# A change to a kernel

A Trainium2 kernel in raw Bass. Each change is traced through the code before it is run; then its result is given, and at the end why.

## The inputs

From the reference program:

~~~python
kernel_name = 'mk_gnn_resnorm_d4_gnn_r32_e96ee6'
~~~

The reference program's inputs, by name, type and shape:

~~~text
x: float32 [625, 512]
src: int32 [20000]
dst: int32 [20000]
edge_attr_64: float32 [20000, 64]
edge_type_10: int32 [20000]
edge_type_8: int32 [20000]
edge_weight: float32 [20000]
L0_gnn_W_self: float32 [512, 512]
L0_gnn_b_self: float32 [512]
L0_gnn_W_rel: float32 [16, 512, 512]
L0_gnn_b_rel: float32 [16, 512]
L1_gnn_U: float32 [512, 64]
L1_gnn_s: float32 [64]
L1_gnn_Vt: float32 [64, 512]
L1_gnn_bias: float32 [512]
L2_gnn_W_e: float32 [64, 512]
L2_gnn_b_e: float32 [512]
L2_gnn_W1: float32 [512, 1024]
L2_gnn_b1: float32 [1024]
L2_gnn_g1: float32 [1024]
L2_gnn_beta1: float32 [1024]
L2_gnn_W2: float32 [1024, 512]
L2_gnn_b2: float32 [512]
L2_gnn_g2: float32 [512]
L2_gnn_beta2: float32 [512]
L2_gnn_eps: float32 []
L3_gnn_Wq: float32 [2, 512, 512]
L3_gnn_bq: float32 [2, 512]
L3_gnn_Wk: float32 [2, 512, 512]
L3_gnn_bk: float32 [2, 512]
L3_gnn_Wv: float32 [2, 512, 512]
L3_gnn_bv: float32 [2, 512]
L3_gnn_Ws: float32 [2, 512, 512]
L3_gnn_bs: float32 [2, 512]
L3_gnn_W1: float32 [512, 1024]
L3_gnn_b1: float32 [1024]
L3_gnn_W2: float32 [1024, 512]
L3_gnn_b2: float32 [512]
L3_gnn_ln_g: float32 [512]
L3_gnn_ln_b: float32 [512]
~~~

## The kernel

This version passes the check below. Parts that the changes do not touch are left out, as marked.

~~~python
from contextlib import ExitStack
import concourse.bass as bass
from concourse import mybir
F32 = mybir.dt.float32
F16 = mybir.dt.float16
FR = mybir.dt.float32r
I32 = mybir.dt.int32
U16 = mybir.dt.uint16
ALU = mybir.AluOpType
ACT = mybir.ActivationFunctionType
X = mybir.AxisListType.X
ds = bass.ds
P = 128
N = 625
T = 125
NT = N // T
NP = N + 1
D = 512
# ... lines 19 to 22 left out
G = NT * R
GC = 5
TC = R * GC
CH = G * GC
assert CH * P >= E + G * (P - 1)
STEP = 8
CHX = CH + STEP
EA = 64
ROW = EA + 4
SRC, DSTL, WGT, SRCI = EA, EA + 1, EA + 2, EA + 3
RANK = 64
HEADS, HD = 8, 64
# ... lines 35 to 46 left out
AHEAD = 3
TURN_AHEAD = AHEAD + 1
PIECES = 16
def done(c):
    return c + 1 + CREDIT
def program(nc, x, src, dst, edge_attr, edge_type, edge_weight, p0, p1, p2, p3, out):
    with ExitStack() as ctx:
        def sb(name, shape, dt=F32):
            return ctx.enter_context(nc.sbuf_tensor(name, shape, dt))
        def sem(name):
            return ctx.enter_context(nc.semaphore(name))
        table = nc.dram_tensor("sorted_rows", (P * CHX, ROW), F32, kind="Internal").ap()
        xb_rows = nc.dram_tensor("x_plus_b_e", (N, D), F32, kind="Internal").ap()
# ... lines 60 to 74 left out
        xN = place("xN", [P, NT, D])
        xT_at = last[0]
        xT = place("xT", [P, KD * N])
# ... lines 78 to 88 left out
        group = place("group", [1, CH], I32)
        tile_of = place("tile_of", [1, CH], I32)
# ... lines 91 to 97 left out
        w_lo = place("w_lo", [P, CH])
        w_hi = place("w_hi", [P, CH], FR)
        PS = ctx.enter_context(nc.psum_tensor("PS", [P, 8, 512], F32))
        xTk = xT[:, :].rearrange("p (k n) -> p k n", n=N)
        identT = ident[0:T, 0:T]
        def view(tensor, at, shape, parts=P):
# ... lines 104 to 116 left out
        past = view(arena, 0, [CH, G], 1)
# ... lines 118 to 123 left out
        group_no = xT[:, 0:G]
        chunk_no = xT[0:1, G:G + CH]
        group_f = xT[0:1, G + CH:G + 2 * CH]
        before = xT[0:T, 600:600 + T]
        ones_m = xT[0:T, 800:800 + P]
        pad = view(wadj, 0, [CHX // PIECES, ROW])
        crowded = xT[:, 950:951]
        slots_f = xT[:, 960:960 + G]
        sorted_rows = view(annex, 0, [CH, ROW])
# ... lines 133 to 147 left out
        h_hi = [place("h_hi_out", [T, NT, D], FR, h_out_at), place("h_hi_in", [T, NT, D], FR, upper_at)]
        h_lo = [place("h_lo_out", [T, NT, D], FR, h_out_at + NT * D),
                place("h_lo_in", [T, NT, D], FR, upper_at + NT * D)]
        h = [view(arena, upper_at - arena_at + (2 + n) * NT * D, [NT, D], T) for n in range(2)]
        h_bias = [view(arena, upper_at - arena_at + 4 * NT * D + n * D, [D], T) for n in range(2)]
# ... lines 153 to 161 left out
        be_row = view(arena, 6000, [D], T)
        xb = view(arena, 6600, [NT, D], T)
        ln_pairs = view(arena, 20000, [NT * N], T)
        row_buf = view(xT, 0, [STEP, ROW])
# ... lines 166 to 168 left out
        zero_w = view(arena, 19620, [T])
# ... lines 170 to 177 left out
        w_e = view(annex, 4 * KD * D, [D])
        w_e_hi = place("w_e_hi", [P, D], FR, annex_at + 9216)
        w_e_lo = place("w_e_lo", [P, D], FR, annex_at + 9728)
        attr2 = place("attr2", [P, 4, 2 * EA], FR, annex_at + 10240)
# ... lines 182 to 190 left out
        q_t = [view(arena, n * KD * N, [KD, N]) for n in range(2)]
        k_t = view(arena, 2 * KD * N, [KD, N])
        val_at = 3 * KD * N
        val = view(arena, val_at, [NT, HEADS * P], T)
# ... lines 195 to 204 left out
        enc = view(wadj, 0, [NT, D], T)
        rest = view(annex, 10880, [NT, D], T)
        with_bias = rest
# ... lines 208 to 261 left out
        h_in = [sem(f"h_in_{side}") for side in ("out", "in")]
        h_biased = [sem(f"h_biased_{side}") for side in ("out", "in")]
        h_hi_ready = [sem(f"h_hi_ready_{side}") for side in ("out", "in")]
        h_split = [sem(f"h_split_{side}") for side in ("out", "in")]
        h_used = [sem(f"h_used_{side}") for side in ("out", "in")]
# ... lines 267 to 279 left out
        xb_ready = sem("xb_ready")
        xb_stored = sem("xb_stored")
# ... lines 282 to 284 left out
        w_e_in = sem("w_e_in")
        w_e_ready = sem("w_e_ready")
# ... lines 287 to 294 left out
        msg_ready = sem("msg_ready")
        agg_psum = sem("agg_psum")
        agg_added = sem("agg_added")
        tile_psum = sem("tile_psum")
        tile_added = sem("tile_added")
        agg_ready = sem("agg_ready")
        h_ready = sem("h_ready")
        z_psum = sem("z_psum")
        z_out = sem("z_out")
        bn_var = sem("bn_var")
        bn_dev = sem("bn_dev")
        bn_ready = sem("bn_ready")
        act_out = sem("act_out")
        back_psum = sem("back_psum")
# ... lines 309 to 314 stand in the diff
        vs_out = sem("vs_out")
        w_used = sem("w_used")
        score_psum = sem("score_psum")
        top_ready = sem("top_ready")
        score_out = sem("score_out")
        probs_out = sem("probs_out")
        turn_psum = sem("turn_psum")
        turn_out = sem("turn_out")
        mixed_part = sem("mixed_part")
        pair_out = sem("pair_out")
        heads_psum = sem("heads_psum")
        tile_out = sem("tile_out")
        o_step = sem("o_step")
# ... lines 328 to 337 left out
        def sync_sort(sp):
            for tile_to, row in ((src_i, src), (dst_i, dst), (typ_i, edge_type), (wgt, edge_weight)):
                sp.dma_start(tile_to, row.rearrange("(p c) -> p c", p=T)).then_inc(edges_in, 16)
            sp.dma_start(xN[0:T, :, :], x.rearrange("(t p) d -> p t d", p=T)).then_inc(x_in, 16)
            sp.dma_start(mat[0], p0["W_self"]).then_inc(mat_in[0], 16)
            sp.dma_start(mat[1], p0["W_rel"][0]).then_inc(mat_in[1], 16)
            sp.dma_start(rows[:, :, 0:EA], edge_attr.rearrange("(p c) e -> p c e", p=T)).then_inc(attr_in, 16)
# ... lines 345 to 364 left out
                    load_matrix(pair * 2 + 4 + j, j)
                    store(pair * 2 + 2 + j)
            load_matrix(PRODUCTS - 1, 0)
            for i in range(PRODUCTS - 3, PRODUCTS):
                store(i)
            sp.wait_ge(scattered, 16 * EC)
            sp.wait_ge(product_stored, 16 * (PRODUCTS + 1))
            with sp.Fori(0, NT) as t:
                sp.wait_ge(sorted_in, t * 16 + 16)
                sp.dma_start(annex[:, ds(t * TC * ROW, TC * ROW)],
                             table_p[:, ds(t * TC * ROW, TC * ROW)]).then_inc(sorted_in, 16)
        def sync_l0(sp):
            def load(side, row, bias):
# ... lines 378 to 389 stand in the diff
            with sp.If(is_packed):
                relations(R)
        def split_rest(eng, unit, i, j):
            for k in range(KD):
                eng.wait_ge(mat_hi_ready, i * KD + k + 1)
                unit.tensor_tensor(mat_lo[:, k, :], mat[j][:, k, :], mat_hi[:, k, :].bitcast(F32),
                                  ALU.subtract).then_inc(mat_lo_ready, 1)
        def pool_sort(pool):
            g = nc.gpsimd
            g.iota(node_f[:, :], pattern=[[1, NP]], base=0, channel_multiplier=0,
                   allow_small_or_imprecise_dtypes=True).then_inc(consts, 1)
            g.iota(group_no, pattern=[[1, G]], base=0, channel_multiplier=0,
                   allow_small_or_imprecise_dtypes=True).then_inc(consts, 1)
            g.iota(chunk_no, pattern=[[1, CH]], base=0, channel_multiplier=0,
# ... lines 404 to 435 left out
        def pe_sort(pe):
            pe.wait_ge(consts, 6)
            pe.wait_ge(x_in, 16)
            transposes(xN)
            pe.wait_ge(x_split, 1)
            multiply(pe, 0, 0, first=True)
# ... lines 442 to 452 left out
        def multiply(pe, i, j, first=False):
            for k in range(KD):
                pe.wait_ge(mat_lo_ready, i * KD + k + 1)
                for t in range(NT):
                    if k == 0:
                        if not first:
# ... lines 459 to 488 left out
        def pe_count_packed(pe):
            mm = nc.tensor.matmul
            pe.sem_inc(counted, CREDIT)
            with pe.Fori(0, CH // 2) as step:
                for j in range(2):
                    c = step * 2 + j
                    pe.wait_ge(onehots, done(c))
                    pe.wait_ge(added, done(c - 2))
                    for at, n in HALVES_P:
                        mm(PS[0:T, 2 * j + at // 512, 0:n], hot_dst[:, j, 0:T], hot_src[:, j, at:at + n],
                           start=True, stop=True)
                    for part in (hot_hi, hot_lo):
                        for at, n in HALVES_P:
                            ins = mm(PS[0:T, 4 + 2 * j + at // 512, 0:n], part[:, j, 0:T], hot_src[:, j, at:at + n],
                                     start=(part is hot_hi), stop=(part is hot_lo))
                    ins.then_inc(counted, 1)
# ... lines 505 to 512 stand in the diff
            mm.then_inc(h_used[1], 1)
            def relations(first):
                with pe.Fori(0, R) as r:
                    q = first + r
                    pe.wait_ge(here_ready, q + 1)
                    block_ = 0
                    for u, n in enumerate(TURNS):
                        if u >= 3:
                            if u % 2:
                                pe.wait_ge(out_act, q * 4 + (u - 3) // 2 + 1)
                            else:
                                pe.wait_ge(out_dve, q * 3 + (u - 3) // 2 + 1)
                        for i in range(n):
                            st, t = divmod(block_, NT)
                            block_ += 1
                            mm = t_.transpose(PS[0:T, 5 + u % 3, i * T2:(i + 1) * T2].bitcast(FR),
# ... lines 529 to 539 stand in the diff
                                    mm = t_.matmul(PS[0:T, t, :], edges, part[:, k, :], start=False,
                                                   stop=(k == NT - 1 and part is h_lo[side]), skip_group_check=True)
                        mm.then_inc(h_used[side], 1)
                pe.wait_ge(h_used[1], first + R + 1)
            relations(0)
            is_packed = pe.value_load(packed[0:1, 0:1], min_val=0, max_val=1)
            with pe.If(is_packed):
                relations(R)
            pe.sem_inc(acc_done, 1)
        def act_turn(act, turn, to):
            for b in range(NT):
                act.wait_ge(xt_psum, NT * turn + b + 1)
                nc.scalar.copy(to[:, b * 4 * T:(b + 1) * 4 * T], PS[:, b, 0:4 * T]).then_inc(xt_ready, 1)
# ... lines 553 to 555 left out
        def act_products(act):
            for b in range(NT):
                act.wait_ge(xt_psum, b + 1)
                nc.scalar.copy(x_hi[:, b * 4 * T:(b + 1) * 4 * T], PS[:, b, 0:4 * T]).then_inc(xt_ready, 1)
            def out_(i, j):
                for t in range(NT):
# ... lines 562 to 564 left out
                    nc.scalar.copy(product[:, t, :], PS[0:T, bank_of(j, t), :]).then_inc(product_out, 1)
            def parts(i, j, ks):
                for k in ks:
# ... lines 568 to 573 left out
                    nc.scalar.copy(mat_hi[:, k, :], mat[j][:, k, :]).then_inc(mat_hi_ready, 1)
# ... lines 575 to 577 left out
            for k in range(KD):
                nc.scalar.copy(mat_hi[:, k, :], mat[0][:, k, :]).then_inc(mat_hi_ready, 1)
# ... lines 580 to 586 left out
        def act_count(act):
            act.sem_inc(counts_out, 2)
            w_hi_f = w_hi[:, :].bitcast(F32)
            with act.Fori(0, NT) as t:
                def counts_to_sbuf(r):
                    act.wait_ge(chunk_done, done(t * TC + (r + 1) * GC - 1))
                    nc.scalar.copy(counts[0:T, ds((t * R + r) * N, N)], two_banks(r % 2 * 2, T)).then_inc(counts_out, 1)
                act.wait_ge(weights_ready, t + 1)
                for i in range(TC):
                    c = t * TC + i
                    act.wait_ge(hot_made, c + 1)
                    act.wait_ge(chunk_done, done(c - 4))
                    for part, w in ((hot_hi, w_hi_f), (hot_lo, w_lo)):
                        ins = nc.scalar.activation(part[:, i % 4, 0:T], hot_dst[:, i % 4, 0:T].bitcast(F32), ACT.Copy,
                                                   scale=w[:, ds(c, 1)])
                    ins.then_inc(hot_scaled, 1)
                    if i % GC == 2 and i > GC:
                        counts_to_sbuf(i // GC - 1)
# ... lines 605 to 614 stand in the diff
                by_rel = counts[0:T, :].rearrange("p (t r n) -> p t r n", t=NT, r=R)
                nc.scalar.copy(here[0:T, :, :], by_rel[:, :, ds(r, 1), :].rearrange("p t a n -> p t (a n)")
                               ).then_inc(here_rounded if rest else here_ready, 1)
            def turn(q, r, rest, more):
                for u in range(0, 7, 2):
                    act.wait_ge(scratch, q * 7 + u + 1)
                    if u == 0:
                        act.wait_ge(h_used[1], q + 1)
                    nc.scalar.copy(turned_blocks(u), PS[0:T, 5 + u % 3, 0:TURNS[u] * T2]).then_inc(out_act, 1)
                rounded(1, q + 1)
                if more:
                    stage(q + 1, r + 1, rest)
                    rounded(0, q + 1)
            def relations(first, rest):
                stage(first, 0, rest)
                rounded(0, first)
                with act.Fori(0, R - 1) as r:
                    turn(first + r, r, rest, True)
                turn(first + R - 1, R - 1, rest, False)
# ... lines 634 to 645 left out
        def link(dve, ins):
            v_steps[0] += 1
            ins.then_inc(v_step, 1)
            dve.wait_ge(v_step, v_steps[0])
        def dve_sort(dve):
            v = nc.vector
            def step(ins):
                link(dve, ins)
# ... lines 654 to 671 left out
            for b in range(NT):
                at = slice(b * 4 * T, (b + 1) * 4 * T)
                ins = v.tensor_tensor(x_lo[:, at], PS[:, b, 0:4 * T], x_hi[:, at].bitcast(F32), ALU.subtract)
# ... lines 675 to 688 left out
            step(v.tensor_tensor(start, upto, chunks_f, ALU.subtract))
# ... lines 690 to 694 left out
            step(v.tensor_tensor(start, start, slots_f, ALU.subtract))
# ... lines 696 to 719 left out
        def split_weights(dve, t):
# ... lines 721 to 726 left out
            v.tensor_tensor(w_lo[:, at], weight, w_hi[:, at].bitcast(F32), ALU.subtract).then_inc(weights_ready, 1)
# ... lines 728 to 730 left out
        def dve_count(dve):
            v = nc.vector
            dve.sem_inc(weights_out, 1)
            with dve.Fori(0, NT) as t:
                split_weights(dve, t)
                for i in range(TC):
                    c = t * TC + i
                    dve.wait_ge(chunk_done, done(c - 4))
                    v.tensor_scalar(hot_dst[:, i % 4, 0:T], node_f[:, 0:T], column(c, DSTL), None, ALU.is_equal)
                    v.tensor_scalar(hot_src[:, i % 4, :], node_f[:, :], column(c, SRC), None, ALU.is_equal).then_inc(hot_made, 1)
                dve.wait_ge(chunk_done, done(t * TC + TC - 1))
# ... lines 742 to 744 left out
        def dve_count_packed(dve):
# ... lines 746 to 753 left out
            step(v.tensor_tensor(past, upto[0:1, :].unsqueeze(1).broadcast_to([1, CH, G]),
                                 chunk_no.unsqueeze(2).broadcast_to([1, CH, G]), ALU.is_le))
# ... lines 756 to 769 left out
            def add(c, j):
                g = dve.value_load(group[0:1, ds(c, 1)], min_val=0, max_val=G - 1)
                t = dve.value_load(tile_of[0:1, ds(c, 1)], min_val=0, max_val=NT - 1)
                dve.wait_ge(counted, done(c))
                dve.wait_ge(added, done(c - 1))
# ... lines 775 to 779 left out
            with dve.Fori(0, CH // 2 - 1) as s_:
# ... lines 781 to 783 left out
            one_hots(CH - 1, 1)
            add(CH - 2, 0)
            add(CH - 1, 1)
            dve.wait_ge(added, done(CH - 1))
        def dve_norm(dve, turn, scale_row=None, shift_row=None, enc_tiles=None, store=False):
            v = nc.vector
            for t in range(NT):
                ins = v.bn_stats(stat[0:T, t, :], xN[0:T, t, :])
            link(dve, ins)
            for t in range(NT):
                ins = v.bn_aggr(mv[0:T, t, :], stat[0:T, t, :])
            link(dve, ins)
            v.tensor_scalar(rstd[0:T, :], mv[0:T, :, 1:2].rearrange("p t a -> p (t a)"), EPS, None,
                            ALU.add).then_inc(var_ready, 1)
            if scale_row is not None:
                for t in range(NT):
                    ins = v.scalar_tensor_tensor(out=xN[0:T, t, :], in0=xN[0:T, t, :], scalar=mv[0:T, t, 0:1],
                                                 in1=scale_row[0:T, :], op0=ALU.subtract, op1=ALU.mult)
                link(dve, ins)
            dve.wait_ge(sd_ready, turn + 1)
            link(dve, v.reciprocal(rstd[0:T, :], sd[0:T, :]))
            for t in range(NT):
                if scale_row is not None:
                    shift = enc_tiles[:, t, :] if shift_row is None else shift_row[0:T, :]
                    ins = v.scalar_tensor_tensor(out=xN[0:T, t, :], in0=xN[0:T, t, :], scalar=rstd[0:T, t:t + 1],
                                                 in1=shift, op0=ALU.mult, op1=ALU.add)
                else:
                    ins = v.tensor_scalar(xN[0:T, t, :], xN[0:T, t, :], mv[0:T, t, 0:1], rstd[0:T, t:t + 1],
                                          ALU.subtract, ALU.mult)
# ... lines 813 to 817 left out
        def over_tiles(row):
            return row[0:T, :].unsqueeze(1).broadcast_to([T, NT, D])
        def dve_relu_and_add(dve, bias):
            v = nc.vector
            for t in range(NT):
                ins = v.tensor_tensor(sums[:, t, :], PS[0:T, t, :], bias[0:T, :], ALU.add)
            link(dve, ins)
            for t in range(NT):
                ins = v.scalar_tensor_tensor(out=xN[0:T, t, :], in0=sums[:, t, :], scalar=0.0, in1=xN[0:T, t, :],
                                             op0=ALU.max, op1=ALU.add)
            link(dve, ins)
        def dve_l0(dve):
            v = nc.vector
# ... lines 831 to 840 stand in the diff
                    by_rel = counts[0:T, :].rearrange("p (t r n) -> p t r n", t=NT, r=R)
                    v.tensor_tensor(here[0:T, :, :], by_rel[:, :, ds(r, 1), :].rearrange("p t a n -> p t (a n)"),
                                    here[0:T, :, :].bitcast(F32), ALU.subtract).then_inc(here_ready, 1)
                dve.wait_ge(here_ready, q + 1)
                v.tensor_tensor(pairs_t, pairs_t, here[0:T, :, :].bitcast(F32), ALU.add).then_inc(here_added, 1)
            def turn(q, r, rest, more):
                for u in range(1, 7, 2):
                    dve.wait_ge(scratch, q * 7 + u + 1)
                    if u == 1:
                        dve.wait_ge(h_used[1], q + 1)
                    v.tensor_copy(turned_blocks(u), PS[0:T, 5 + u % 3, 0:TURNS[u] * T2]).then_inc(out_dve, 1)
                split(1, q + 1)
                if more:
# ... lines 854 to 861 stand in the diff
            split(1, 0)
            dve.wait_ge(zeroed, 1)
            relations(0, False)
            is_packed = dve.value_load(packed[0:1, 0:1], min_val=0, max_val=1)
            with dve.If(is_packed):
                relations(R, True)
            dve.wait_ge(acc_done, 1)
            for t in range(NT):
                ins = v.scalar_tensor_tensor(out=xN[0:T, t, :], in0=PS[0:T, t, :], scalar=0.0, in1=xN[0:T, t, :],
                                             op0=ALU.max, op1=ALU.add)
            link(dve, ins)
            dve_norm(dve, 0)
        def sync_l1(sp):
# ... lines 875 to 879 left out
            load_rows(sp, be_row, p2["b_e"], p1_in, T)
        def pe_l1(pe):
            t_ = nc.tensor
            pe.wait_ge(x_ready, 1)
            transposes(xN)
# ... lines 885 to 887 left out
                for k in range(KD):
                    mm = t_.matmul(PS[0:T, 5, t * RANK:(t + 1) * RANK], xTk[:, k, t * T:(t + 1) * T], u_w[:, k, :],
                                   start=(k == 0), stop=(k == KD - 1))
            mm.then_inc(support_psum, 1)
            pe.wait_ge(support_ready, 1)
            for h, (at, n) in enumerate(HALVES):
                for t in range(NT):
                    mm = t_.matmul(PS[0:RANK, 6 + h, 0:n], support[:, t, :], wadj_t[:, t, at:at + n],
                                   start=(t == 0), stop=(t == NT - 1))
            mm.then_inc(mixed_psum, 1)
            pe.wait_ge(mixed_ready, 1)
            for t in range(NT):
# ... lines 900 to 908 stand in the diff
            ins.then_inc(mixed_ready, 1)
            act_deviation(act, 1)
        def dve_l1(dve):
            v = nc.vector
            link(dve, v.tensor_reduce(has_in[0:T, :], pairs_t, X, ALU.max))
            v.tensor_scalar(has_in[0:T, :], has_in[0:T, :], 1.0, None, ALU.min)
            link(dve, v.tensor_scalar(ln_pairs, pairs[0:T, :], 1.0, None, ALU.max))
            v.tensor_scalar(pairs[0:T, :], pairs[0:T, :], 0.0, FAR, ALU.is_equal, ALU.mult).then_inc(clipped, 1)
            dve.wait_ge(p1_in, 16 * 5)
            dve.wait_ge(support_psum, 1)
            v.tensor_tensor(support, PS[0:T, 5, 0:NT * RANK].rearrange("p (t n) -> p t n", n=RANK),
                            s_row.unsqueeze(1).broadcast_to([T, NT, RANK]), ALU.mult).then_inc(support_ready, 1)
            dve.wait_ge(logs_ready, 1)
# ... lines 922 to 931 stand in the diff
            for to, what in ((w1, "W1"), (w2, "W2"), (b1_c, "b1"), (g1_c, "g1"), (beta1_c, "beta1"),
# ... lines 933 to 940 stand in the diff
                sp.wait_ge(msg_sum, done(c - 7))
                sp.dma_start(row_buf[:, 2 * pair:2 * pair + 2, :].rearrange("p c e -> p (c e)"),
                             table_p[:, ds(c * ROW, 2 * ROW)]).then_inc(rows_in[pair], 16)
            with sp.Fori(0, CH // STEP) as step:
                for pair in range(STEP // 2):
                    load_pair(step * STEP + 2 * pair, pair)
            for pair in range(3):
                load_pair(CH + 2 * pair, pair)
        def rows_there(eng, c, j):
# ... lines 950 to 956 stand in the diff
                pool.sem_inc(pool_tick, 1)
                g.indirect_dma_start(out=x_src[:, j, :], out_offset=None, in_=xb_rows,
                                     in_offset=bass.IndirectOffsetOnAxis(
                                         ap=row_buf[:, j, SRCI:SRCI + 1].bitcast(I32), axis=0)
                                     ).then_inc(src_in[j], 16)
            with pool.Fori(0, CH // STEP) as step:
                for j in range(STEP):
# ... lines 964 to 969 stand in the diff
            t_ = nc.tensor
            pe.sem_inc(attr_psum, CREDIT)
            pe.sem_inc(edge_psum, CREDIT)
            pe.sem_inc(agg_psum, CREDIT)
            pe.wait_ge(p2_in, 16 * 9)
            pe.wait_ge(x_ready, 2)
            def turn_attr(c, j):
                pe.wait_ge(attr_lo, done(c - j % 2 + 1))
                pe.wait_ge(attr_out, done(c - 2))
                t_.transpose(PS[:, j % 2, 0:P].bitcast(FR), attr2[:, j % 4, :], ident_r[:, :]).then_inc(attr_psum, 1)
            def edge_product(c, j):
                pe.wait_ge(attr_out, done(c))
                pe.wait_ge(msg_sum, done(c - 4))
                t_.matmul(PS[:, edge_bank(j), :], attr_t[:, j % 4, :], w_e_hi[:, :], start=True, stop=False)
                t_.matmul(PS[:, edge_bank(j), :], attr_t[:, j % 4, :], w_e_lo[:, :], start=False, stop=True
                          ).then_inc(edge_psum, 1)
            def sum_messages(c, j, bank, alone):
                pe.wait_ge(hot_ready, done(c))
                if j % 2 == 0:
                    pe.wait_ge(msg_ready, done(c))
                    ins = t_.matmul(PS[0:T, bank, :], hot_dst2[:, j % 4, 0:T].bitcast(F32), msg[:, j // 2 % 2, :], start=alone, stop=alone,
                                    skip_group_check=True)
                else:
                    pe.wait_ge(msg_split, done(c))
# ... lines 994 to 998 left out
            def sum_by_dst(c, j):
                pe.wait_ge(agg_added, done(c - 2))
# ... lines 1001 to 1003 left out
            def zero_bank(first):
                return t_.matmul(PS[0:T, 4, :], zero_w, node_f[:, 0:D], start=first, stop=not first, skip_group_check=True)
            def steps(n, first, sum_):
                with pe.Fori(0, n) as step:
                    c0 = first + step * STEP
                    for j in range(STEP):
                        edge_product(c0 + j + AHEAD, (j + AHEAD) % STEP)
                        turn_attr(c0 + j + TURN_AHEAD, (j + TURN_AHEAD) % STEP)
                        sum_(c0 + j, j)
            pe.wait_ge(w_e_ready, 1)
            for c in range(TURN_AHEAD):
                turn_attr(c, c)
            for c in range(AHEAD):
                edge_product(c, c)
            is_packed = pe.value_load(packed[0:1, 0:1], min_val=0, max_val=1)
            with pe.If(is_packed):
                steps(CH // STEP, 0, sum_by_dst)
# ... lines 1021 to 1026 left out
            pe.wait_ge(attr_out, done(CH + TURN_AHEAD - 1))
            pe.wait_ge(h_ready, 1)
# ... lines 1029 to 1055 left out
            mm.then_inc(back_psum, 1)
        def act_l2(act):
            act.sem_inc(attr_out, CREDIT)
            act.sem_inc(msg_ready, CREDIT)
            def round_attr(c, j):
                rows_there(act, c, j)
                act.wait_ge(attr_psum, done(c - 3))
                nc.scalar.copy(attr2[:, j % 4:j % 4 + 2, 0:EA], row_buf[:, j:j + 2, 0:EA]).then_inc(attr_hi, 2)
            def keep_attr(c, j):
                act.wait_ge(attr_psum, done(c))
                act.wait_ge(edge_psum, done(c - 4))
                nc.scalar.copy(attr_t[:, j % 4, :], PS[:, j % 2, 0:P]).then_inc(attr_out, 1)
            def relu(c, j):
                act.wait_ge(msg_sum, done(c))
                act.wait_ge(agg_psum, done(c - 4))
                nc.scalar.activation((msg_hi if j % 2 else msg)[:, j // 2 % 2, :], msg_in[:, j % 4, :], ACT.Relu).then_inc(msg_ready, 1)
# ... lines 1072 to 1077 left out
            for c in range(AHEAD):
                relu(c, c)
            with act.Fori(0, CH // STEP) as step:
                c0 = step * STEP
                for j in range(STEP):
                    keep_attr(c0 + j + TURN_AHEAD, (j + TURN_AHEAD) % STEP)
                    relu(c0 + j + AHEAD, (j + AHEAD) % STEP)
                    if j % 2 == 0:
                        round_attr(c0 + j + 6, (j + 6) % STEP)
            act_turn(act, 2, h_t)
            use = 0
            tiles = 0
            for phase, (z, bias, parts) in enumerate(((z1, b1_c, 2 * KD), (z2, b2_c, KD))):
                for m in range(parts):
                    for at, n in HALVES:
                        act.wait_ge(z_psum, use + 1)
                        nc.scalar.activation(z[:, m, at:at + n], PS[:, use % 8, 0:n], ACT.Identity,
                                             bias=bias[:, m:m + 1]).then_inc(z_out, 1)
                        use += 1
                act.wait_ge(bn_var, phase + 1)
                nc.scalar.activation(bn_sd[:, 0:parts], bn_ve[:, 0:parts], ACT.Sqrt).then_inc(bn_dev, 1)
                act.wait_ge(bn_ready, phase + 1)
                for m in range(parts):
                    nc.scalar.activation(z[:, m, :], z[:, m, :], ACT.Silu, bias=shift_c[:, m:m + 1],
                                         scale=scale_c[:, m:m + 1]).then_inc(act_out, 1)
# ... lines 1103 to 1109 stand in the diff
            def rest_of_attr(c, j):
                dve.wait_ge(attr_hi, done(c + 1))
                v.tensor_tensor(attr2[:, j % 4:j % 4 + 2, EA:2 * EA], row_buf[:, j:j + 2, 0:EA],
                                attr2[:, j % 4:j % 4 + 2, 0:EA].bitcast(F32), ALU.subtract).then_inc(attr_lo, 2)
            def message(c, j):
                rows_there(dve, c, j)
                dve.wait_ge(agg_psum, done(c - 4))
                v.tensor_scalar(hot_dst2[:, j % 4, 0:T], node_f[:, 0:T], row_buf[:, j, DSTL:DSTL + 1], None,
                                ALU.is_equal).then_inc(hot_ready, 1)
                dve.wait_ge(edge_psum, done(c))
                dve.wait_ge(src_in[j], (c - j) * (16 // STEP) + 16)
                dve.wait_ge(msg_ready, done(c - 4))
                v.tensor_tensor(msg_in[:, j % 4, :], PS[:, edge_bank(j), :], x_src[:, j, :], ALU.add).then_inc(msg_sum, 1)
            def add(c, j):
                t = dve.value_load(tile_of[0:1, ds(c, 1)], min_val=0, max_val=NT - 1)
                dve.wait_ge(agg_psum, done(c))
                dve.wait_ge(agg_added, done(c - 1))
                to = agg[:, ds(t, 1), :].rearrange("p a d -> p (a d)")
                v.tensor_tensor(to, PS[0:T, 4 + j % 2, :], to, ALU.add).then_inc(agg_added, 1)
            def rest_of_message(c, j):
                dve.wait_ge(msg_ready, done(c))
                dve.wait_ge(agg_psum, done(c - 4))
                n = j // 2 % 2
# ... lines 1133 to 1142 stand in the diff
            rest_of_attr(2, 2)
            rest_of_attr(4, 4)
            for c in range(AHEAD):
                message(c, c)
            def steps(n, first, add_):
                with dve.Fori(0, n) as step:
                    c0 = first + step * STEP
                    for j in range(STEP):
                        message(c0 + j + AHEAD, (j + AHEAD) % STEP)
                        if j % 2 == 0:
                            rest_of_message(c0 + j + 1, j + 1)
                        else:
                            rest_of_attr(c0 + j + 5, (j + 5) % STEP)
# ... lines 1156 to 1158 left out
            with dve.If(is_packed):
                v.memset(agg, 0.0).then_inc(agg_ready, 1)
                dve.wait_ge(agg_ready, 1)
                steps(CH // STEP, 0, add)
                dve.wait_ge(agg_added, done(CH - 1))
# ... lines 1164 to 1175 left out
            link(dve, v.tensor_scalar(eps_c, eps_c, 1.0, None, ALU.add))
            v.scalar_tensor_tensor(out=agg, in0=xN[0:T, :, :], scalar=eps_c, in1=agg, op0=ALU.mult,
                                   op1=ALU.add).then_inc(h_ready, 1)
            out_uses = 0
            for phase, (z, parts, gain, offset) in enumerate(((z1, 2 * KD, g1_c, beta1_c), (z2, KD, g2_c, beta2_c))):
# ... lines 1181 to 1185 left out
                link(dve, ins)
                for m in range(parts):
                    ins = v.bn_aggr(bn_mv[:, m, :], bn_stat[:, m, :].rearrange("p (a b) -> p a b", b=6))
                link(dve, ins)
# ... lines 1190 to 1193 left out
                link(dve, v.reciprocal(bn_ve[:, 0:parts], bn_sd[:, 0:parts]))
                link(dve, v.tensor_tensor(scale_c[:, 0:parts], bn_ve[:, 0:parts], gain[:, 0:parts], ALU.mult))
                link(dve, v.tensor_tensor(bn_ve[:, 0:parts], mean, scale_c[:, 0:parts], ALU.mult))
                v.tensor_tensor(shift_c[:, 0:parts], offset[:, 0:parts], bn_ve[:, 0:parts],
                                ALU.subtract).then_inc(bn_ready, 1)
            dve.wait_ge(back_psum, 1)
            for t in range(NT):
                ins = v.tensor_tensor(xN[0:T, t, :], PS[0:T, t, :], xN[0:T, t, :], ALU.add)
            link(dve, ins)
            dve_norm(dve, 2)
        def sync_l3(sp):
            sp.wait_ge(back_psum, 1)
# ... lines 1206 to 1221 left out
            sp.dma_start(mlp2, p3["W2"]).then_inc(mlp_in, 16)
            for t in range(NT):
                sp.wait_ge(tile_normed, t + 1)
                sp.dma_start(out[t * T:(t + 1) * T, :], xN[0:T, t, :]).then_inc(stored, 16)
            sp.wait_ge(stored, 16 * NT)
        STEPS = NT * HEADS
        def through(n):
            return n + 1 + 2
        def qk_emptied(eng, l, use):
            eng.wait_ge(qk_out, l * 4 * KD + use + 1 + 1)
            if use < 2 * KD:
                eng.wait_ge(q_odd_out, l * 2 * KD + use + 1 + 1)
        def pe_l3(pe):
# ... lines 1235 to 1240 stand in the diff
                pe.wait_ge(l3_x, l + 1)
                transposes(xN)
                pe.wait_ge(xt_ready, NT * 3 + NT + l * NT)
                pe.wait_ge(l3_in, l * 128 + 128)
                use = 0
                for w in range(2):
                    for m in range(KD):
                        for at, n in HALVES:
                            if use >= 8:
                                qk_emptied(pe, l, use - 8)
                            for k in range(KD):
                                mm = t_.matmul(PS[:, use % 8, 0:n], w_qkvs[w][:, k, m * P:(m + 1) * P],
                                               xTk[:, k, at:at + n], start=(k == 0), stop=(k == KD - 1))
# ... lines 1254 to 1270 left out
                def score(n):
                    h, t = divmod(n, NT)
                    pe.wait_ge(score_out, through(l * STEPS + n - 2))
                    for at, m in HALVES_B:
                        mm = t_.matmul(PS[0:T, n % 2 * 2 + at // 512, 0:m], q_t[h % 2][:, h // 2, t * T:(t + 1) * T],
# ... lines 1276 to 1284 left out
                def mix(n):
# ... lines 1286 to 1290 left out
                    for at, m in HALVES_B:
                        mm = t_.matmul(PS[:, 6 + at // 512, 0:m], val[:, st, h * P:(h + 1) * P],
# ... lines 1293 to 1311 left out
            transposes(xN)
# ... lines 1313 to 1330 left out
        def act_l3(act):
# ... lines 1332 to 1334 left out
            with act.Fori(0, LAYERS) as l:
                for b in range(NT):
                    act.wait_ge(xt_psum, 3 * NT + l * NT + b + 1)
                    nc.scalar.copy(xT[:, b * 4 * T:(b + 1) * 4 * T], PS[:, b, 0:4 * T]).then_inc(xt_ready, 1)
                act.wait_ge(l3_in, l * 128 + 128)
                use = 0
                for to, bias, n_p in ((q_t[0], bq_c, HD), (k_t, bk_c, P)):
# ... lines 1342 to 1347 left out
                def exponent(n):
                    act.wait_ge(score_out, through(l * STEPS + n))
                    act.wait_ge(turn_psum, through(l * STEPS + n - 2))
                    nc.scalar.activation(probs[:, n % 2, :], scores[:, n % 2, :], ACT.Exp,
                                         bias=minus_top[:, n % 4:n % 4 + 1], scale=float(HD) ** -0.5,
                                         accum_out=denom[:, n % NT, n // NT:n // NT + 1]).then_inc(probs_out, 1)
                def keep_turned(n):
# ... lines 1355 to 1358 left out
                    nc.scalar.copy(probs_t[:, h % 2, :].rearrange("p (s n) -> p s n", n=N)[:, :, t * T:(t + 1) * T],
                                   two_banks(4, T, NT * P).rearrange("p (t n) -> p t n", n=P)[:, :, 0:T]
                                   ).then_inc(turn_out, 1)
                def keep_pair(j):
                    act.wait_ge(mixed_part, l * STEPS + (j + 1) * 2 * NT)
                    for at, m in HALVES_B:
                        ins = nc.scalar.copy(mixed_t[:, j, at:at + m], PS[:, 6 + at // 512, 0:m])
# ... lines 1366 to 1375 left out
            act_turn(act, 3 + LAYERS, xT)
            act.wait_ge(l3_rows, 64)
            use = 0
            for m in range(2 * KD):
                for at, n in HALVES:
                    act.wait_ge(hid_psum, use + 1)
                    nc.scalar.activation(hid[:, m, at:at + n], PS[:, use % 8, 0:n], ACT.Relu,
                                         bias=mb1_c[:, m:m + 1]).then_inc(hid_out, 1)
                    use += 1
            act_deviation(act, 4)
            act_deviation(act, 5)
        def dve_l3(dve):
            v = nc.vector
# ... lines 1389 to 1398 stand in the diff
                for m in range(KD):
                    for at, n in HALVES:
                        dve.wait_ge(proj, l * (4 * KD + 2 * NT) + use + 1)
                        v.tensor_scalar(q_t[1][HD:P, m, at:at + n], PS[HD:P, use % 8, 0:n], bq_c[HD:P, m:m + 1], None,
                                        ALU.add).then_inc(q_odd_out, 1)
                        use += 1
                use = 4 * KD
                def two_heads(row, n):
                    return row.rearrange("p (j a d) -> p j a d", a=2, d=HD)[:, :, n, :]
                for t in range(NT):
                    dve.wait_ge(proj, l * (4 * KD + 2 * NT) + use + 1)
                    for n in range(2):
                        to = val[:, t, :].rearrange("p (j a d) -> p j a d", a=2, d=P)[:, :, n, n * HD:(n + 1) * HD]
                        ins = v.tensor_tensor(to, two_heads(PS[0:T, use % 8, :], n), two_heads(bv_row, n), ALU.add)
                    ins.then_inc(vs_out, 1)
                    use += 1
                for t in range(NT):
                    dve.wait_ge(proj, l * (4 * KD + 2 * NT) + use + 1)
                    v.tensor_tensor(rest[:, t, :], PS[0:T, use % 8, :], bs_row, ALU.add).then_inc(vs_out, 1)
                    use += 1
                dve.wait_ge(vs_out, l * 2 * NT + 2 * NT + 1)
                v.tensor_tensor(rest, rest, enc, ALU.add).then_inc(o_step, 1)
                def mask(n):
# ... lines 1422 to 1429 left out
                    v.tensor_scalar(minus_top[:, n % 4:n % 4 + 1], top[:, n % 4:n % 4 + 1], -float(HD) ** -0.5, None,
                                    ALU.mult).then_inc(score_out, 1)
                def finish(t):
# ... lines 1433 to 1441 left out
                    v.tensor_tensor(xN[0:T, t, :].rearrange("p (h d) -> p h d", d=HD),
                                    PS[0:T, t, :].rearrange("p (h d) -> p h d", d=HD),
                                    inv[:, t, :].unsqueeze(2).broadcast_to([T, HEADS, HD]), ALU.mult).then_inc(tile_out, 1)
                    dve.wait_ge(tile_out, l * NT + t + 1)
                    v.tensor_tensor(xN[0:T, t, :], xN[0:T, t, :], rest[:, t, :], ALU.add).then_inc(o_step, 1)
# ... lines 1447 to 1451 left out
                dve.sem_inc(l3_x, 1)
            dve.wait_ge(l3_rows, 64)
            dve_norm(dve, 3, ln_g, ln_b)
            link(dve, v.tensor_tensor(with_bias, xN[0:T, :, :], over_tiles(mb2_row), ALU.add))
            link(dve, v.tensor_scalar(enc, enc, 2.0, None, ALU.mult))
            link(dve, v.tensor_tensor(enc, enc, over_tiles(ln_b), ALU.add))
            dve.wait_ge(mlp_psum, 1)
            for t in range(NT):
                ins = v.tensor_tensor(xN[0:T, t, :], PS[0:T, t, :], with_bias[:, t, :], ALU.add)
            link(dve, ins)
            dve_norm(dve, 4, ln_g, enc_tiles=enc)
            dve_norm(dve, 5, store=True)
        @block.sync
        def _(sp):
            sync_sort(sp)
            sync_l0(sp)
            sync_l1(sp)
            sync_l2(sp)
            sync_l3(sp)
        @block.gpsimd
        def _(pool):
# ... lines 1473 to 1478 stand in the diff
            pe.wait_ge(plan_ready, 1)
            is_packed = pe.value_load(packed[0:1, 0:1], min_val=0, max_val=1)
            with pe.If(is_packed):
                pe_count_packed(pe)
            with pe.Else():
                pe_count(pe)
            pe_l0(pe)
            pe_l1(pe)
            pe_l2(pe)
            pe_l3(pe)
        @block.scalar
        def _(act):
# ... lines 1491 to 1524 left out
def kernel(**inputs):
# ... lines 1526 to 1548 left out
    def given(name, v):
        arrays[name] = v
        return nc.dram_tensor(name, v.shape, mybir.dt.from_np(v.dtype), kind="ExternalInput").ap()
# ... lines 1552 to 1556 left out
~~~

## The check

Each version is built for the chip and then run in the instruction-level simulator with its race detector on. The run must end, and the outputs must be finite and agree with the reference within bounds. A version can fail by a data race, a semaphore race, a deadlock, NaN or inf, wrong values, a read of memory that it has not written, or a refusal by the build. The simulator fills memory that was never written with NaN and refuses most reads of bytes that still belong to an earlier tile.

## Change 1, to the kernel above

~~~diff
--- before.py
+++ after.py
@@ -309,6 +309,8 @@
         l3_x = sem("l3_x")
         l3_in = sem("l3_in")
         l3_rows = sem("l3_rows")
+        q_zeroed = sem("q_zeroed")
+        val_zeroed = sem("val_zeroed")
         proj = sem("proj")
         qk_out = sem("qk_out")
         q_odd_out = sem("q_odd_out")
@@ -378,12 +380,12 @@
                 sp.dma_start(h[side], row.rearrange("a (t p) d -> p (a t) d", p=T)).then_inc(h_in[side], 16)
                 sp.dma_start(h_bias[side], bias.to_broadcast((T, D))).then_inc(h_in[side], 16)
             sp.wait_ge(product_psum, NT * PRODUCTS)
-            sp.sem_inc(h_split[0], 1)
+            sp.sem_inc(h_split[0], NT)
             load(1, products[0:1], p0["b_self"].rearrange("(a d) -> a d", a=1))
             def relations(first):
                 with sp.Fori(0, R) as r:
                     for side in range(2):
-                        sp.wait_ge(h_split[side], first + r + 1)
+                        sp.wait_ge(h_split[side], (first + r + 1) * NT)
                         load(side, products[ds(r + 1 + side * R, 1)], p0["b_rel"][ds(r + side * R, 1), :])
             relations(0)
             is_packed = sp.value_load(packed[0:1, 0:1], min_val=0, max_val=1)
@@ -505,8 +507,8 @@
         def pe_l0(pe):
             t_ = nc.tensor
             pe.wait_ge(tallied, 1)
-            pe.wait_ge(h_split[1], 1)
             for t in range(NT):
+                pe.wait_ge(h_split[1], t + 1)
                 for part in (h_hi[1], h_lo[1]):
                     mm = t_.matmul(PS[0:T, t, :], ident_r[0:T, 0:T], part[:, t, :],
                                    start=(part is h_hi[1]), stop=False, skip_group_check=True)
@@ -529,11 +531,11 @@
                                               here[0:T2, t, st * T:(st + 1) * T], ident_r[0:T2, 0:T2])
                         mm.then_inc(scratch, 1)
                     for side in range(2):
-                        pe.wait_ge(h_split[side], q + 2)
                         if side == 1:
                             pe.wait_ge(out_act, q * 4 + 4)
                             pe.wait_ge(out_dve, q * 3 + 3)
                         for k in range(NT):
+                            pe.wait_ge(h_split[side], (q + 1) * NT + k + 1)
                             for t in range(NT):
                                 edges = here[0:T, k, t * T:(t + 1) * T] if side == 0 else turned[0:T, k, t, 0:T]
                                 for part in (h_hi[side], h_lo[side]):
@@ -605,10 +607,11 @@
                 counts_to_sbuf(R - 1)
         def act_l0(act):
             def rounded(side, q):
-                act.wait_ge(h_biased[side], q + 1)
                 if side == 0:
                     act.wait_ge(h_used[0], q + 1)
-                nc.scalar.copy(h_hi[side][:, :, :], h[side]).then_inc(h_hi_ready[side], 1)
+                for t in range(NT):
+                    act.wait_ge(h_biased[side], q * NT + t + 1)
+                    nc.scalar.copy(h_hi[side][:, t, :], h[side][:, t, :]).then_inc(h_hi_ready[side], 1)
             def stage(q, r, rest):
                 act.wait_ge(h_used[0], q + 1)
                 act.wait_ge(here_added, q + 1)
@@ -831,10 +834,12 @@
             step = [0]
             def split(side, q):
                 dve.wait_ge(h_in[side], q * 32 + 32)
-                v.tensor_tensor(h[side], h[side], over_tiles(h_bias[side]), ALU.add).then_inc(h_biased[side], 1)
-                dve.wait_ge(h_hi_ready[side], q + 1)
-                v.tensor_tensor(h_lo[side][:, :, :], h[side], h_hi[side][:, :, :].bitcast(F32),
-                                ALU.subtract).then_inc(h_split[side], 1)
+                for t in range(NT):
+                    v.tensor_tensor(h[side][:, t, :], h[side][:, t, :], h_bias[side], ALU.add).then_inc(h_biased[side], 1)
+                for t in range(NT):
+                    dve.wait_ge(h_hi_ready[side], q * NT + t + 1)
+                    v.tensor_tensor(h_lo[side][:, t, :], h[side][:, t, :], h_hi[side][:, t, :].bitcast(F32),
+                                    ALU.subtract).then_inc(h_split[side], 1)
             def add_here(q, r, rest):
                 if rest:
                     dve.wait_ge(here_rounded, r + 1)
@@ -854,8 +859,11 @@
                     add_here(q + 1, r + 1, rest)
                     split(0, q + 1)
             def relations(first, rest):
-                add_here(first, 0, rest)
+                if rest:
+                    add_here(first, 0, rest)
                 split(0, first)
+                if not rest:
+                    add_here(first, 0, rest)
                 with dve.Fori(0, R - 1) as r:
                     turn(first + r, r, rest, True)
                 turn(first + R - 1, R - 1, rest, False)
@@ -900,9 +908,9 @@
                 mm = t_.matmul(PS[0:T, t, :], mixed[:, t * T:(t + 1) * T], vt_w, start=True, stop=True)
             mm.then_inc(l1_psum, 1)
         def act_l1(act):
+            act_turn(act, 1, xT)
             act.wait_ge(clipped, 1)
             nc.scalar.activation(ln_pairs, ln_pairs, ACT.Ln).then_inc(logs_ready, 1)
-            act_turn(act, 1, xT)
             act.wait_ge(mixed_psum, 1)
             for h, (at, n) in enumerate(HALVES):
                 ins = nc.scalar.copy(mixed[:, at:at + n], PS[0:RANK, 6 + h, 0:n])
@@ -922,10 +930,16 @@
             dve.wait_ge(clipped, 1)
             v.scalar_tensor_tensor(out=pairs[0:T, :], in0=ln_pairs, scalar=float(HD) ** 0.5, in1=pairs[0:T, :],
                                    op0=ALU.mult, op1=ALU.add)
+            v.memset(zero_w, 0.0)
+            dve.wait_ge(w_e_in, 32)
+            link(dve, v.tensor_copy(w_e_hi[:, :], w_e))
+            link(dve, v.memset(w_e_lo[:, :].bitcast(F32), 0.0))
+            v.tensor_tensor(w_e_lo[0:EA, :], w_e[0:EA, :], w_e_hi[0:EA, :].bitcast(F32), ALU.subtract).then_inc(w_e_ready, 1)
             dve.wait_ge(l1_psum, 1)
             dve_relu_and_add(dve, b1_row)
             dve_norm(dve, 1)
-            v.tensor_tensor(xb, xN[0:T, :, :], over_tiles(be_row), ALU.add).then_inc(xb_ready, 1)
+            for t in range(NT):
+                v.tensor_tensor(xb[:, t, :], xN[0:T, t, :], be_row, ALU.add).then_inc(xb_ready, 1)
         def sync_l2(sp):
             for half in range(2):
                 sp.dma_start(w_e[half * EA:(half + 1) * EA, :], p2["W_e"]).then_inc(w_e_in, 16)
@@ -933,8 +947,9 @@
                              (b2_c[:, 0:KD], "b2"), (g2_c[:, 0:KD], "g2"), (beta2_c[:, 0:KD], "beta2")):
                 sp.dma_start(to, p2[what]).then_inc(p2_in, 16)
             load_rows(sp, eps_c, p2["eps"], p2_in, T)
-            sp.wait_ge(xb_ready, 1)
-            sp.dma_start(xb_rows.rearrange("(t p) d -> p t d", p=T), xb).then_inc(xb_stored, 16)
+            for t in range(NT):
+                sp.wait_ge(xb_ready, t + 1)
+                sp.dma_start(xb_rows[t * T:(t + 1) * T, :], xb[:, t, :]).then_inc(xb_stored, 16)
             def load_pair(c, pair):
                 sp.wait_ge(attr_lo, done(c - 7))
                 sp.wait_ge(hot_ready, done(c - 7))
@@ -950,7 +965,7 @@
             eng.wait_ge(rows_in[j // 2], (c - j) * (16 // STEP) + 16)
         def pool_l2(pool):
             g = nc.gpsimd
-            pool.wait_ge(xb_stored, 16)
+            pool.wait_ge(xb_stored, 16 * NT)
             def gather(c, j):
                 rows_there(pool, c, j)
                 pool.wait_ge(msg_sum, done(c - STEP))
@@ -964,6 +979,16 @@
                     gather(step * STEP + j, j)
             for j in range(AHEAD):
                 gather(CH + j, j)
+        def pool_l3(pool):
+            g = nc.gpsimd
+            pool.wait_ge(h_ready, 1)
+            pool.wait_ge(msg_ready, done(CH + AHEAD - 1))
+            g.memset(val, 0.0).then_inc(val_zeroed, 1)
+            pool.wait_ge(val_zeroed, 1)
+            g.memset(q_t[1][0:HD, :, :], 0.0).then_inc(q_zeroed, 1)
+            pool.wait_ge(q_zeroed, 1)
+            pool.wait_ge(back_psum, 1)
+            g.memset(q_t[0][HD:P, :, :], 0.0).then_inc(q_zeroed, 1)
         def edge_bank(j):
             return (2, 3, 6, 7)[j % 4]
         def pe_l2(pe):
@@ -1103,7 +1128,6 @@
             act_deviation(act, 2)
         def dve_l2(dve):
             v = nc.vector
-            v.memset(zero_w, 0.0)
             dve.sem_inc(msg_sum, CREDIT)
             dve.sem_inc(hot_ready, CREDIT)
             dve.sem_inc(agg_added, CREDIT)
@@ -1133,10 +1157,6 @@
                 v.scalar_tensor_tensor(out=msg_lo[:, n, :], in0=msg_in[:, j % 4, :], scalar=0.0,
                                        in1=msg_hi[:, n, :].bitcast(F32),
                                        op0=ALU.max, op1=ALU.subtract).then_inc(msg_split, 2)
-            dve.wait_ge(w_e_in, 32)
-            link(dve, v.tensor_copy(w_e_hi[:, :], w_e))
-            link(dve, v.memset(w_e_lo[:, :].bitcast(F32), 0.0))
-            v.tensor_tensor(w_e_lo[0:EA, :], w_e[0:EA, :], w_e_hi[0:EA, :].bitcast(F32), ALU.subtract).then_inc(w_e_ready, 1)
             dve.sem_inc(attr_lo, CREDIT)
             dve.sem_inc(msg_split, CREDIT)
             rest_of_attr(0, 0)
@@ -1235,6 +1255,7 @@
             t_ = nc.tensor
             pe.sem_inc(w_used, 1)
             pe.wait_ge(x_ready, 3)
+            pe.wait_ge(q_zeroed, 2)
             for q in (score_psum, turn_psum):
                 pe.sem_inc(q, 2)
             with pe.Fori(0, LAYERS) as l:
@@ -1389,10 +1410,9 @@
             dve.sem_inc(vs_out, 1)
             dve.sem_inc(score_out, 2)
             dve.sem_inc(q_odd_out, 1)
-            v.memset(q_t[0][HD:P, :, :], 0.0)
-            v.memset(q_t[1][0:HD, :, :], 0.0)
-            link(dve, v.memset(val, 0.0))
-            v.tensor_copy(enc, xN[0:T, :, :]).then_inc(l3_x, 1)
+            dve.wait_ge(val_zeroed, 1)
+            dve.sem_inc(l3_x, 1)
+            v.tensor_copy(enc, xN[0:T, :, :])
             with dve.Fori(0, LAYERS) as l:
                 dve.wait_ge(l3_in, l * 128 + 128)
                 use = 0
@@ -1473,6 +1493,7 @@
             pool_sort(pool)
             pool_l0(pool)
             pool_l2(pool)
+            pool_l3(pool)
         @block.tensor
         def _(pe):
             pe_sort(pe)
~~~

### Trace

1. Hunks in diff order.
- New semaphores `q_zeroed`, `val_zeroed`.
- `sync_l0`: the credit on `h_split[0]` becomes `NT`; the reload wait becomes `(first + r + 1) * NT`.
- `pe_l0`: waits per tile on `h_split` for the self product and for each `k` of a relation.
- `act_l0`: `rounded` copies `h_hi` per tile.
- `dve_l0`: `split` adds bias and subtracts per tile; `relations` puts `split(0, first)` before the first `add_here` when not `rest`.
- `act_l1`: `act_turn(act, 1, xT)` goes before the `Ln` on `ln_pairs`.
- `dve_l1`: gains the `zero_w` memset and the `w_e_hi`/`w_e_lo` split; `xb` is made per tile.
- `sync_l2`/`pool_l2`: four stores of `xb`, and a wait for `16 * NT`.
- `pool_l3`: memsets `val` and halves of `q_t`; PE waits `q_zeroed` 2.
- `dve_l2`: loses the moved lines.
- `dve_l3`: loses its memsets, waits `val_zeroed`, and raises `l3_x` before the `enc` copy.

2. Counts of `h_split`, NT = 4. Side 1: `split(1, 0)` brings it to 4; the self loop waits 1, 2, 3, 4. Relation q uses `split(1, q + 1)`, which takes it from 4(q+1) to 4(q+2); PE waits `(q + 1) * NT + k + 1`: 5..8 for q=0, 9..12 for q=1. Side 0: the credit is 4, and `split(0, q)` takes it from 4+4q to 8+4q, so the same formula holds. For the second pass q = R + r and the counters continue. The counts match at first, middle and last trips.

3. Can SP reload `h[side]` while a tile is still in use? For r=0 it waits 4: the credit on side 0, all four self subtractions on side 1. For r=1 it waits 8, the last subtraction of relation 0. ACT's reads of `h` precede `h_hi_ready`, which DVE waited for, and every bias read precedes the subtractions. Closed by `sp.wait_ge(h_split[side], (first + r + 1) * NT)`.

4. `h_biased` and `h_hi_ready`: DVE raises `h_biased` four times per q; ACT waits `q * NT + t + 1`, copies, and raises `h_hi_ready`; DVE waits the same number. The same-engine read of freshly biased `h[side][:, t, :]` is covered, because this chain through ACT gives a semaphore wait for it. The overwrite of `h_hi[1]` still follows ACT's `act.wait_ge(h_used[1], q + 1)`, and side 0 keeps its `h_used[0]` wait before the loop. `h_lo` is written only after `h_hi_ready`, so it inherits both.

5. Does the reorder in `relations` deadlock? ACT runs `stage(0, ...)` then `rounded(0, 0)`. `stage(0)` waits `here_added` 1. Before the change `add_here(0)` itself waited for `here_ready` from that stage, so that 1 cannot come from `add_here(0)`. Thus ACT passes `stage`, meets `h_biased[0]` raised by DVE, and returns `h_hi_ready[0]`; DVE then does `add_here(0)`. For the `rest` pass, `here_rounded` needs DVE's subtract before `here_ready`, and that order is unchanged. `stage(q + 1)` waits `here_added` q+2, given by the later `add_here(q)`. No cycle appears.

6. Operand shapes: `h_bias[side]` is `view(..., [D], T)`, used as [125, 512], the same as `h[side][:, t, :]`. `be_row` has the same form. Both are SBUF and legal for VectorE.

7. `act_l1`: `act_turn` needs `xt_psum`, which PE gives after `x_ready` 1. PE then waits for `xt_ready`, and no turn step needs `logs_ready`. DVE meets `support_psum` before `logs_ready`, and of ACT's work in `act_l1` `support_psum` needs only the turned xT. ACT then waits `clipped`, raised before that. The xT overwrite now may precede DVE's clip lines; these name `pairs`, `has_in`, `ln_pairs` (arena 20000..22500). `pairs` is a live operand of later lines after xT has been rewritten, so it is not in xT.

8. Moved `w_e` split: `w_e_in` 32 comes from the first two DMAs of `sync_l2`, issued before the `xb_ready` waits. `sync_l1` is partly left out, so a wait in it cannot be checked; the printed lines show no dependence on later DVE work. The link after the `w_e_lo` memset orders the partial overwrite on partitions 0..63. PE waits `w_e_ready` 1, which also follows the `zero_w` memset. `v_steps` is a build-time count in straight-line code, so the moved links still match.

9. Lifetime of the early writes. `zero_w` is arena 19620..19745, `ln_pairs` starts at 20000, `xb` is 6600..9160, `be_row` is 6000..6512: disjoint. `w_e_hi`, `w_e_lo` are annex 9216..10240; `w_e` is 8192..8704. `xb`, `ln_pairs` are clear of them. Where `sums` and the layer 1 weights lie is left out, so overlap with them cannot be decided; nothing printed shows one.

10. `xb`: tile t is raised as `xb_ready` t+1 and stored to rows `t*T:(t+1)*T`, the same mapping as `(t p) d`. Four DMAs share `xb_stored`, and the Trainium skill's DMA page warns that intermediate values prove nothing; the only printed wait is for the full 64. That closes the gather's read of DRAM.

11. `pool_l3`: ACT raises `msg_ready` CREDIT + AHEAD + CH times, exactly `done(CH + AHEAD - 1)`. ACT's last `keep_attr` precedes its last `relu`. `h_ready` follows DVE's aggregate. `val` spans arena 7500..12620, `q_t[1]` 2500..5000 on partitions 0..63, `q_t[0]` 0..2500 on 64..127 after `back_psum`. Could z1, z2, `h_t` or `agg` lie under `val` after `h_ready`? Their places are left out. The split of waits, with only `q_t[0]` held for `back_psum`, fits a layout but does not prove it. The old `xb` bytes at 7500..9160 were stored before the first gather, hence before this.

12. Readers of the zeros: PE waits `q_zeroed` 2 before any layer, and the first memset's completion is waited for by Pool itself. DVE waits `val_zeroed` before writing data columns of `val`. DVE writes `q_t[1][HD:P]`, Pool `q_t[1][0:HD]`: disjoint. PE raised `back_psum` in `pe_l2`, before its `q_zeroed` wait, so no cycle.

13. `l3_x` raised before the `enc` copy: PE's first transposes need xN, which `x_ready` 3 covers. Only DVE reads `enc`, after `dve.wait_ge(vs_out, l * 2 * NT + 2 * NT + 1)`; those increments sit on later DVE instructions, and the Vector queue is strict FIFO, so this wait covers the copy. xN is overwritten by DVE itself only after the same wait, so the copy's read is done.

14. Weighing: all printed counts and chains hold. The riskiest new access is the Pool memset of `val` during the tail of layer 2, closed as far as printed by `pool.wait_ge(h_ready, 1)` with the full `msg_ready` count; a hidden overlap with z1 or `h_t`, giving a race, is the main remaining risk, then `sums` over `zero_w`. The forecast is a pass.

Verdict before the run: it passes the check (chance of passing: 76 in 100).

### Result

The version passed the check.

## Why change 1 passed

A near version failed with a data race:

~~~text
RaceCondition: Serialization hazard (Pool instruction with Q7 core 4 writing SBUF partitions 64-79 then Pool instruction with Q7 core 0 writing SBUF partitions 64-79): the earlier instruction is Pool instruction #393 and engine Pool is only synchronized with Pool instructions through #189 when the current instruction issues; two Q7 cores both reading, or both writing, the same 16 SBUF partitions at the same time can corrupt data and hang the Pool engine (seen on trn2 hardware). Make the Pool engine wait for the earlier instruction's completion before it issues the current one.
Earlier instruction:
[cut]
~~~

From that version to this one:

~~~diff
--- before.py
+++ after.py
@@ -985,5 +985,7 @@
             pool.wait_ge(msg_ready, done(CH + AHEAD - 1))
             g.memset(val, 0.0).then_inc(val_zeroed, 1)
+            pool.wait_ge(val_zeroed, 1)
             g.memset(q_t[1][0:HD, :, :], 0.0).then_inc(q_zeroed, 1)
+            pool.wait_ge(q_zeroed, 1)
             pool.wait_ge(back_psum, 1)
             g.memset(q_t[0][HD:P, :, :], 0.0).then_inc(q_zeroed, 1)
~~~

The place most easily broken is `pool_l3`, which turns three Vector memsets into Pool memsets on overlapping partitions. By the settled core count, Q7 cores are counted from an operand's start partition. `val` starts at partition 0 and covers T = 125, so core 4 writes 64-79. `q_t[0][HD:P, :, :]` starts at 64, so its core 0 writes 64-79.

The near version's message names exactly these two cores and partitions. The earlier instruction, #393, is therefore likely the `val` memset and the later one the `q_t[0]` memset; the message is cut and prints neither.

The rule comes from the message: two cores must not both write the same 16 partitions at once, even at different addresses. The Trainium skill's GPSIMD page adds that consecutive Pool instructions are no barrier. In the near version `pool.wait_ge(back_psum, 1)` stood before the last memset but did not make Pool synchronized with #393.

Here `pool.wait_ge(val_zeroed, 1)` waits for the `val` memset's own completion. `pool.wait_ge(q_zeroed, 1)` does the same for `q_t[1][0:HD, :, :]`, which covers 0-63 with cores 0-3. That pair shares no partitions with `q_t[0][HD:P]`, so the first wait alone likely suffices (not run).

On a chip. No chip run of this version is shown, and a pass in the simulator leaves that open.

The trace in hindsight. The forecast was right, but the deciding hazard was never tested. Step 12 notes that completion "is waited for by Pool itself" without saying why, and never maps cores to partitions.

N = 625 and T = 125 give NT = 5. False steps:
- 1: "four stores"; five.
- 2: "NT = 4", "brings it to 4", "1, 2, 3, 4", "from 4(q+1) to 4(q+2)", "5..8", "9..12", "the credit is 4", "from 4+4q to 8+4q"; 5, 5, 1..5, from 5(q+1) to 5(q+2), 6..10, 11..15, 5, from 5+5q to 10+5q.
- 3: "it waits 4", "all four", "it waits 8"; 5, five, 10.
- 4: "four times per q"; five.
- 7: "20000..22500"; 20000 + 3125 = 23125.
- 10: "Four DMAs", "the full 64"; five, 80.

The formulas still match with 5. Step 8 rested on left-out lines of `sync_l1`, and steps 9 and 11 on left-out layouts; the pass settles these for the simulator only.

To carry over. When memsets move to Pool, map each operand's Q7 cores from its start partition, and require a wait on the earlier instruction's completion wherever different cores write the same 16 partitions, even at disjoint addresses.
